# A change to a kernel

A Trainium2 kernel in raw Bass. Each change is traced through the code before it is run; then its result is given, and at the end why.

## The inputs

The reference program's inputs, by name, type and shape:

~~~text
L0_attn_x: float32 [16, 512, 128]
L0_attn_sf_w: float32 [128, 128]
L0_attn_sf_b: float32 [128]
L0_attn_mask: float32 [128, 128]
L0_attn_wq: float32 [128, 128]
L0_attn_bq: float32 [128]
L0_attn_wk: float32 [128, 128]
L0_attn_bk: float32 [128]
L0_attn_wv: float32 [128, 128]
L0_attn_bv: float32 [128]
L0_attn_wo: float32 [128, 128]
L0_attn_bo: float32 [128]
L0_attn_ff1_w: float32 [512, 128]
L0_attn_ff1_b: float32 [512]
L0_attn_ff2_w: float32 [128, 512]
L0_attn_ff2_b: float32 [128]
L0_attn_g1: float32 [128]
L0_attn_b1: float32 [128]
L0_attn_g2: float32 [128]
L0_attn_b2: float32 [128]
L0_attn_g3: float32 [128]
L0_attn_b3: float32 [128]
L0_ffn_wg: float32 [32, 128]
L0_ffn_w1: float32 [32, 128, 128]
L0_ffn_w2: float32 [32, 128, 128]
L0_ffn_w3: float32 [32, 128, 128]
L0_ffn_sw1: float32 [128, 128]
L0_ffn_sw2: float32 [128, 128]
L0_ffn_sw3: float32 [128, 128]
~~~

## The kernel

This version passes the check below. Parts that the changes do not touch are left out, as marked.

~~~python
from contextlib import ExitStack
import concourse.bass as bass
from concourse import mybir
FP32 = mybir.dt.float32
BF16 = mybir.dt.bfloat16
I32 = mybir.dt.int32
U32 = mybir.dt.uint32
ALU = mybir.AluOpType
ACT = mybir.ActivationFunctionType
AX = mybir.AxisListType.X
P = 128
NB, SEQ, D = 16, 512, 128
TILES = SEQ // P
NH, DH = 16, 8
FFC = 4
NE, TOPK, GROUPS, TOPG = 32, 4, 8, 4
GE = NE // GROUPS
# ... lines 18 to 25 stand in the diff
NS = len(PARTS_Q)
# ... lines 27 to 37 stand in the diff
        self.n = copies * r + k
        self.par = k % copies
        self.half = r + k // copies
    def shift(self, by):
        return Batch(self.r, self.k + by, self.copies)
    def live(self):
        return not isinstance(self.n, int) or 0 <= self.n < NB
def after(engine, semaphore, value):
    if isinstance(value, int) and value <= 0:
        return
    engine.wait_ge(semaphore, value)
def due(b, slot, at):
    sequence = b.shift(-(at // SLOTS))
    return sequence if at % SLOTS == slot and sequence.live() else None
# ... lines 52 to 55 left out
    for b in range(-2, NB + 4):
        iteration(Batch(0, b))
def build(nc, x, sfT, maskT, wqT, wkT, wvT, woT, ff1T, ff2T, sf_b, bq, bk, bv, bo, ff1_b, ff2_b,
# ... lines 59 to 66 stand in the diff
    y4_v = y4.rearrange("(b t p k) d -> b p t k d", p=P, t=TILES, k=TOPK)
    y4_half = y4.rearrange("(h p c) d -> h p c d", p=P, c=TILES * TOPK // 2)
    xT = nc.dram_tensor("xT", [NB, D, SEQ], FP32, kind="Internal").ap()
    with ExitStack() as ctx:
        place = ctx
        def sb(name, shape, dt=FP32):
            return place.enter_context(nc.sbuf_tensor(name, shape, dt))
        def pair(name, shape, dt=FP32):
            return [sb(f"{name}_{i}", shape, dt) for i in range(2)]
        def sem(name):
            return ctx.enter_context(nc.semaphore(name))
# ... lines 78 to 81 left out
        SW1, SW2, SW3 = sb("SW1", [P, D]), sb("SW2", [P, D]), sb("SW3", [P, D])
        SFB, BV, BO, FF2B = sb("SFB", [P, D]), sb("BV", [P, D]), sb("BO", [P, D]), sb("FF2B", [P, D])
        BQ, BK, BQS = sb("BQ", [P, 1]), sb("BK", [P, 1]), sb("BQS", [P, 1])
        G1, B1, G2, B2 = sb("G1", [P, 1]), sb("B1", [P, 1]), sb("G2", [P, 1]), sb("B2", [P, 1])
        G3, B3, FF1B = sb("G3", [P, 1]), sb("B3", [P, 1]), sb("FF1B", [P, FFC])
        IDENT = sb("IDENT", [P, P])
        CAUSAL = sb("CAUSAL", [P, 2 * P])
# ... lines 89 to 95 stand in the diff
        seq_scope = ExitStack()
        place = seq_scope
        X, X1B, XFB = pair("X", [P, TILES, D]), pair("X1B", [P, TILES, D]), pair("XFB", [P, TILES, D])
        X1 = sb("X1", [P, TILES, D])
        XM = sb("XM", [P, TILES, D])
        XS = sb("XS", [P, TILES, D])
        NORM_C, NORM_D = sb("NORM_C", [P, TILES, D]), sb("NORM_D", [P, TILES, D])
# ... lines 103 to 117 left out
        CTX, CTXT = sb("CTX", [P, TILES, D]), sb("CTXT", [P, SEQ])
        H1 = sb("H1", [P, FFC, SEQ])
        ROWS = pair("ROWS", [P, TILES, ROW])
# ... lines 121 to 137 stand in the diff
        O = ctx.enter_context(nc.psum_tensor("O", [P, 512], FP32))
        LA = ctx.enter_context(nc.psum_tensor("LA", [P, 512], FP32))
        LB = ctx.enter_context(nc.psum_tensor("LB", [P, 512], FP32))
        LC = ctx.enter_context(nc.psum_tensor("LC", [P, 512], FP32))
        first_in, qkv_in, rest_in, filled = sem("first_in"), sem("qkv_in"), sem("rest_in"), [sem(f"filled{i}") for i in range(3)]
        x_in = [sem("x_in0"), sem("x_in1")]
        stack_in = [sem("stack_in0"), sem("stack_in1")]
        rows_sent = [sem("rows_sent0"), sem("rows_sent1")]
        x2_stored = [sem("x2_stored0"), sem("x2_stored1")]
        y4_zeroed = sem("y4_zeroed")
        xT_saved = sem("xT_saved")
        tok_next = sem("tok_next")
        setup_pool, setup_dve, setup_act = sem("setup_pool"), sem("setup_dve"), sem("setup_act")
        stacks_zeroed, sfw_ready, qk_weights = sem("stacks_zeroed"), sem("sfw_ready"), sem("qk_weights")
        dve_slots = sem("dve_slots")
        (xsf_ready, n1_ready, t1_done, n1T_ready, sf_done, x1_ready, x_used, n2_ready, t2_done,
         n2T_ready, q_done, q01_ready, qr_ready, q2_ready, q3_ready, k_done, k01_ready, kr_ready, k2_ready,
         k3_ready, v_done, v_ready) = (sem(n) for n in (
# ... lines 156 to 158 left out
        aggr_done = [sem(f"aggr_done{i}") for i in range(4)]
        eps_added = [sem(f"eps_added{i}") for i in range(4)]
        rstd_ready = [sem(f"rstd_ready{i}") for i in range(4)]
        sc_ready, relu_act, relu_dve = sem("sc_ready"), sem("relu_act"), sem("relu_dve")
# ... lines 163 to 169 left out
            return ATT[hg % 2][:, :, :].rearrange("p s (k q) -> p (s k) q", k=2)[:, :, P:2 * P]
        pv_done, o_saved, ot_done, ctx_ready = sem("pv_done"), sem("o_saved"), sem("ot_done"), sem("ctx_ready")
        (ct_done, ctT_ready, wo_done, xm_ready, xs_ready, n3_ready, t3_done, n3T_ready, ff2_done,
# ... lines 173 to 184 stand in the diff
        first_sp = [(SFT[:, :], sfT), (G1[:, :], g1)]
        first_act = [(MASKT[:, :], maskT), (B1[:, :], b1), (SFB[:, :], sf_b.partition_broadcast(P))]
        qkv_sp = [(H1[:, 0, 0:D], wqT), (G2[:, :], g2), *by_side(BQ, bq), (WV[:, :], wvT)]
        qkv_act = [(H1[:, 1, 0:D], wkT), (B2[:, :], b2), *by_side(BK, bk), (BV[:, :], bv.partition_broadcast(P))]
        rest_sp = [(BO[:, :], bo.partition_broadcast(P)), (FF2B[:, :], ff2_b.partition_broadcast(P)), (WO[:, :], woT),
                   (FF1[:, :], ff1T), (G3[:, :], g3), (FF2[:, :, :], ff2T.rearrange("(c f) d -> f c d", f=P)),
                   (B3[:, :], b3), (FF1B[:, :], ff1_b), (WG[:, :], wgT), (SW1[:, :], sw1), (SW2[:, :], sw2),
# ... lines 192 to 198 stand in the diff
        seq_block = seq_scope.enter_context(nc.Block())
        @seq_block.sync
        def _(sp):
# ... lines 202 to 208 left out
            def iteration(b):
                c, e, nxt = b.shift(1), b.shift(-2), b.shift(2)
                if nxt.live() and not (isinstance(nxt.n, int) and nxt.n == 0):
                    after(sp, x_used, nxt.n - 1)
                    sp.dma_start(X[nxt.par][:, :, :], x_v[bass.ds(nxt.n, 1)].rearrange("o p t d -> (o p) t d")
                                 ).then_inc(x_in[nxt.par], 16)
                if e.live():
                    sp.wait_ge(x2_ready, e.n + 1)
                    sp.dma_start(x2_v[bass.ds(e.n, 1)].rearrange("o p t d -> (o p) t d"),
                                 ROWS[e.par][:, :, 0:D]).then_inc(x2_stored[e.par], 16)
                    sp.wait_ge(x2T_ready, e.n + 1)
                    sp.dma_start(xT[bass.ds(e.n, 1)].rearrange("o d t -> (o d) t"), X2T[:, :]).then_inc(xT_saved, 16)
                if c.live():
# ... lines 222 to 224 left out
                    for part in range(3):
                        for stack, parts, order, ready in (
# ... lines 227 to 229 left out
                            for at in range(NS):
                                if order[at] == part:
# ... lines 232 to 235 left out
                                    ).then_inc(stack_in[c.par], 16)
            run_sequences(iteration)
        @seq_block.gpsimd
        def _(pool):
            nc.gpsimd.memset(IDENT[:, :], 0.0).then_inc(setup_pool, 1)
            nc.gpsimd.memset(CAUSAL[:, :], 1.0).then_inc(setup_pool, 1)
            nc.gpsimd.memset(EARLIER[:, :], 1.0).then_inc(setup_pool, 1)
            nc.gpsimd.memset(NEGHALF[:, :], -0.5).then_inc(setup_pool, 1)
            nc.gpsimd.memset(EPS[:, :], LN_EPS).then_inc(setup_pool, 1)
            nc.gpsimd.memset(ZERO[:, :], 0.0).then_inc(setup_pool, 1)
            nc.gpsimd.memset(STEP[:, :], float(TOPK * SEQ)).then_inc(setup_pool, 1)
            nc.gpsimd.iota(IOTA_I[:, :], pattern=[[1, NE]], base=0, channel_multiplier=0).then_inc(setup_pool, 1)
            nc.gpsimd.iota(TOK_I[:, :], pattern=[[TOPK * P, CT]], base=0, channel_multiplier=TOPK).then_inc(setup_pool, 1)
            pool.wait_ge(setup_pool, 9)
            nc.gpsimd.affine_select(out=IDENT[:, :], in_=IDENT[:, :], compare_op=ALU.not_equal, fill=1.0, base=0,
                                    pattern=[[-1, P]], channel_multiplier=1).then_inc(setup_pool, 1)
# ... lines 252 to 265 stand in the diff
                pool.wait_ge(eps_added[i], b.n + 1)
                nc.gpsimd.tensor_tensor(RSTD[i][:, :], VE[i][:, :], NEGHALF[:, :], ALU.pow
                                        ).then_inc(rstd_ready[i], 1)
            def row_bc(vec):
                return vec[:, :].unsqueeze(1).to_broadcast([P, TILES, D])
            def scatter(f, at):
# ... lines 272 to 278 stand in the diff
                        pool.wait_ge(filled[f.n], 16 * NE)
                pool.indirect_dma_start(
                    out=slots[:, :], out_offset=bass.IndirectOffsetOnAxis(ap=IDX[f.par][:, tile, k:k + 1], axis=0),
                    in_=ROWS[f.par][:, tile, :], in_offset=None, bounds_check=last_slot, oob_is_err=False,
                ).then_inc(rows_sent[f.par], 16)
            def iteration(b):
                for s in range(SLOTS):
                    if c := due(b, s, POOL_AT["rstd0"]):
                        rstd(0, c)
                    if c := due(b, s, POOL_AT["xsf"]):
                        if c.n == 0:
                            pool.wait_ge(first_in, FIRST_IN)
                        pool.wait_ge(x_in[c.par], 16 * (c.half + 1))
# ... lines 292 to 322 left out
                    if d := due(b, s, POOL_AT["rstd2"]):
                        rstd(2, d)
                    if d := due(b, s, POOL_AT["xs"]):
                        pool.wait_ge(xm_ready, d.n + 1)
                        after(pool, x2_ready, d.n)
                        nc.gpsimd.tensor_tensor(XS[:, :, :], XM[:, :, :], XFB[d.par][:, :, :], ALU.add
# ... lines 329 to 360 stand in the diff
            run_sequences(iteration)
        @seq_block.vector
        def _(dve):
# ... lines 364 to 366 left out
            def set_up(n, s):
                if (n, s) == (-2, 18):
                    dve.wait_ge(first_in, FIRST_IN)
                    nc.vector.tensor_tensor(SFW[:, :], SFT[:, :], MASKT[:, :], ALU.mult).then_inc(sfw_ready, 1)
# ... lines 371 to 379 left out
                if (n, s) == (-1, 10):
                    nc.vector.memset(O[:, :], 0.0).then_inc(setup_dve, 1)
                    for i in range(2):
# ... lines 383 to 393 stand in the diff
                for t in range(TILES):
                    last = nc.vector.bn_stats(STATS[i][:, t, :], src[:, t, :])
# ... lines 396 to 423 left out
            def context(b, hg, step):
# ... lines 425 to 433 left out
                nc.vector.tensor_tensor(dst, lc[:, :, :, 0:DH],
                                        RDEN[:, :, :].unsqueeze(3).to_broadcast([P, TILES, 4, DH]),
                                        ALU.mult).then_inc(ctx_ready, 1)
                return None
            def iteration(b):
                for s in range(SLOTS):
# ... lines 440 to 442 left out
                    last, owed = None, False
                    if c := due(b, s, DVE_AT["stats0"]):
                        dve.wait_ge(x_in[c.par], 16 * (c.half + 1))
                        last = stats(0, X[c.par])
                    if c := due(b, s, DVE_AT["norm0"]):
                        after(dve, t2_done, c.n)
                        normalise(0, NORM[0], X[c.par], c).then_inc(n1_ready, 1)
                        owed, last = owed or last is not None, None
                    if c := due(b, s, DVE_AT["x1"]):
# ... lines 452 to 455 left out
                        owed, last = owed or last is not None, None
                    if c := due(b, s, DVE_AT["stats1"]):
                        dve.wait_ge(x1_ready, c.n + 1)
                        last = stats(1, X1)
                    if c := due(b, s, DVE_AT["norm1"]):
                        dve.wait_ge(t1_done, c.n + 1)
                        normalise(1, NORM[1], X1, c).then_inc(n2_ready, 1)
                        owed, last = owed or last is not None, None
                    if c := due(b, s, DVE_AT["v_out"]):
                        if c.n == 0:
                            dve.wait_ge(setup_dve, SETUP_DVE - 1)
                        dve.wait_ge(v_done, c.n + 1)
                        after(dve, pv_done, 4 * (c.n - 1))
                        nc.vector.tensor_tensor(
                            VONE[c.par][:, :, :, 0:DH], LA[:, :].rearrange("p (t h c) -> p t h c", t=TILES, h=NH),
                            BV[:, :].rearrange("p (h c) -> p h c", h=NH).unsqueeze(1).to_broadcast(
                                [P, TILES, NH, DH]), ALU.add).then_inc(v_ready, 1)
                        owed, last = owed or last is not None, None
                    for step, name in enumerate(("den", "rden", "ctx")):
                        for hg in range(4):
                            if q := due(b, s, DVE_AT[name] + 5 * hg):
                                owed, last = owed or last is not None, context(q, hg, step)
                    if d := due(b, s, DVE_AT["xm"]):
# ... lines 479 to 483 left out
                        owed, last = owed or last is not None, None
# ... lines 485 to 487 left out
                    if d := due(b, s, DVE_AT["norm2"]):
                        after(dve, t3_done, d.n)
                        normalise(2, NORM[2], XM, d).then_inc(n3_ready, 1)
                        owed, last = owed or last is not None, None
                    if d := due(b, s, DVE_AT["xf"]):
# ... lines 493 to 496 left out
                        owed, last = owed or last is not None, None
                    if e := due(b, s, DVE_AT["stats3"]):
                        dve.wait_ge(xf_ready, e.n + 1)
                        last = stats(3, XS)
                    if e := due(b, s, DVE_AT["norm3"]):
                        after(dve, rows_sent[e.par], SENT * e.half)
                        after(dve, x2_stored[e.par], 16 * e.half)
                        normalise(3, ROWS[e.par], XS, e).then_inc(x2_ready, 1)
# ... lines 505 to 510 stand in the diff
                    if e := due(b, s, DVE_AT["group_max"]):
# ... lines 512 to 598 stand in the diff
                        if q := due(b, s, DVE_AT[f"aggr{i}"]):
                            aggregate(i)
                            owed, last = owed or last is not None, None
                    if last is None and owed:
                        last = nc.vector.memset(TICK[:, :], 0.0)
                    if last is not None:
# ... lines 605 to 609 left out
        def _(act):
# ... lines 611 to 620 left out
            act.wait_ge(setup_pool, SETUP_POOL)
# ... lines 622 to 642 left out
            def iteration(b):
                for s in range(SLOTS):
                    if (b.n, s) == (0, 0):
                        act.wait_ge(setup_dve, SETUP_DVE)
# ... lines 647 to 649 left out
                    for band, e in fills.get((b.n, s), ()):
                        lo, hi = BANDS[band]
                        act.dma_start(slots_v[e, :, lo:hi, :], FILL[:, lo:hi, :]).then_inc(filled[band], 16)
# ... lines 653 to 670 left out
                    if c := due(b, s, ACT_AT["q_out"]):
# ... lines 672 to 674 left out
                        if p.live():
                            act.wait_ge(stack_in[p.par], STACKED * (p.half + 1))
# ... lines 677 to 705 left out
                    for i in range(FFC):
                        if d := due(b, s, ACT_AT["h1"][i]):
# ... lines 708 to 710 left out
                            nc.scalar.activation(H1[:, i, :], (LB, LC)[i % 2][:, :], ACT.Relu, bias=FF1B[:, i:i + 1]
                                                 ).then_inc(h1_ready, 1)
                    if e := due(b, s, ACT_AT["x2T"]):
                        act.wait_ge(t4_done, e.n + 1)
                        after(act, logits_done, e.n)
# ... lines 716 to 724 stand in the diff
            pe.wait_ge(setup_pool, SETUP_POOL)
            LA_USERS = {"t1": (n1T_ready, 1, 1), "logits": (lg_ready, 1, 1), "sf": (x1_ready, 1, 1),
                        "t2": (n2T_ready, 1, 1), "q": (q01_ready, 1, 1), "k": (k01_ready, 1, 1),
                        "v": (v_ready, 1, 1), "counts": (pos_ready, 1, 1)}
            LB_USERS = {"ct": (ctT_ready, 1, 1), "wo": (xm_ready, 1, 1),
                        "t3": (n3T_ready, 1, 1), "ff2": (xf_ready, 1, 1)}
            LC_USERS = {"t4": (x2T_ready, 1, 1)}
# ... lines 732 to 739 left out
            def bank_read(users, user, sequence):
# ... lines 741 to 743 left out
                for name in others[:1] if not isinstance(sequence.n, int) else others:
                    semaphore, counts, which = users[name]
                    count = done_before(sequence, start, start_of(name))
                    if not isinstance(count, int) or count > 0:
                        pe.wait_ge(semaphore, counts * (count - 1) + which)
# ... lines 749 to 752 left out
            def by_token(psum, srcT, weight, width):
# ... lines 754 to 757 left out
            def scores(b, s):
                hg, j = divmod(s, 5)
                if s == 0:
                    pe.wait_ge(stack_in[b.par], STACKED * (b.half + 1))
# ... lines 762 to 788 left out
            def context(b, hg, key):
                if key == 0:
                    if b.n == 0 and hg == 0:
                        pe.wait_ge(setup_dve, SETUP_DVE)
# ... lines 793 to 806 left out
            def iteration(b):
                for s in range(SLOTS):
# ... lines 809 to 817 left out
                    if c := due(b, s, PE_AT["t1"]):
                        pe.wait_ge(n1_ready, c.n + 1)
                        bank_read(LA_USERS, "t1", c)
                        transposes(LA, lambda t: NORM[0][:, t, :]).then_inc(t1_done, 1)
                    if c := due(b, s, PE_AT["sf"]):
# ... lines 823 to 826 left out
                        by_token(LA, NORMT[0], SFW[:, :], D).then_inc(sf_done, 1)
                    if c := due(b, s, PE_AT["t2"]):
                        pe.wait_ge(n2_ready, c.n + 1)
                        bank_read(LA_USERS, "t2", c)
                        transposes(LA, lambda t: NORM[1][:, t, :]).then_inc(t2_done, 1)
# ... lines 832 to 843 left out
                    if c := due(b, s, PE_AT["v"]):
                        bank_read(LA_USERS, "v", c)
                        by_token(LA, NORMT[1], WV[:, :], D).then_inc(v_done, 1)
# ... lines 847 to 850 left out
                    if d := due(b, s, PE_AT["wo"]):
# ... lines 852 to 855 left out
                        by_token(LB, CTXT, WO[:, :], D).then_inc(wo_done, 1)
# ... lines 857 to 877 left out
                    if e := due(b, s, PE_AT["t4"]):
                        pe.wait_ge(x2_ready, e.n + 1)
                        bank_read(LC_USERS, "t4", e)
                        transposes(LC, lambda t: ROWS[e.par][:, t, 0:D]).then_inc(t4_done, 1)
                    if e := due(b, s, PE_AT["logits"]):
                        pe.wait_ge(x2T_ready, e.n + 1)
                        bank_read(LA_USERS, "logits", e)
                        by_token(LA, X2T, WG[:, :], NE).then_inc(logits_done, 1)
                    if e := due(b, s, PE_AT["counts"]):
                        pe.wait_ge(sel_ready, e.n + 1)
# ... lines 888 to 895 left out
                        last.then_inc(counts_done, 1)
# ... lines 897 to 900 left out
        DEEP, YDEEP = 4, 6
        def ring(name, shape, dt=FP32, n=DEEP):
            return [sb(f"{name}_{i}", shape, dt) for i in range(n)]
# ... lines 904 to 909 stand in the diff
        Y4, RES = ring("Y4", [P, TILES, TOPK, D], FP32, YDEEP), ring("RES", [P, TILES, D], FP32, YDEEP)
        SUMS = 8
        FSTATS, FMV = ring("FSTATS", [P, TILES, 6], FP32, SUMS), ring("FMV", [P, TILES, 2], FP32, SUMS)
        FVE, FRSTD, FSHIFT = (ring(n, [P, TILES], FP32, SUMS) for n in ("FVE", "FRSTD", "FSHIFT"))
        list_in = [sem(f"list_in{i}") for i in range(DEEP)]
        shared_in = [sem("shared_in0"), sem("shared_in1")]
        scattered = [sem(f"scattered{i}") for i in range(DEEP)]
# ... lines 917 to 922 stand in the diff
            sem(n) for n in ("high_ready", "low_ready", "four_ready", "total_done", "fstats_done", "faggr_done", "feps_added",
                             "frstd_ready", "shift_ready", "res_ready"))
        SHARED = -1
        CHUNKS = []
# ... lines 927 to 930 left out
        OWN = [k for k, ch in enumerate(CHUNKS) if ch[0] != SHARED]
# ... lines 932 to 937 left out
        def _(sp):
            for i in range(2):
                sp.wait_ge(rows_sent[i], SENT * NB // 2)
                sp.wait_ge(x2_stored[i], 16 * NB // 2)
            sp.wait_ge(xT_saved, 16 * NB)
            for e in range(NE):
                q = e % DEEP
                after(sp, out_saved, (e - DEEP) * PER + 3)
                sp.dma_start(LIST[q][:, :, :], slots_v[e]).then_inc(list_in[q], 16)
# ... lines 947 to 953 left out
            for q in range(DEEP):
                sp.wait_ge(scattered[q], SCATTERED * NE // DEEP)
# ... lines 956 to 959 left out
        def _(pool):
# ... lines 961 to 974 left out
            def rstd(a):
                q = a % SUMS
                pool.wait_ge(faggr_done, a + 1)
                nc.gpsimd.tensor_tensor(FVE[q][:, :], FMV[q][:, :, 1], EPS[:, :], ALU.add).then_inc(feps_added, 1)
# ... lines 979 to 981 left out
            for b in range(NB + 3):
                if b < NB:
                    y = Y4[b % YDEEP]
                    pool.wait_ge(y_in[b % YDEEP], 16 * (b // YDEEP + 1))
                    nc.gpsimd.tensor_tensor(y[:, :, 2, :], y[:, :, 2, :], y[:, :, 3, :], ALU.add).then_inc(low_ready, 1)
# ... lines 987 to 1018 left out
        def _(dve):
            def destinations(e):
# ... lines 1021 to 1031 stand in the diff
                nc.vector.tensor_tensor(IDS[q][:, :], RANK[r][:, :], LIST[q][:, :, ID_AT], ALU.add
                                        ).then_inc(ids_ready, 1)
            def save(k):
                e, tile0, n = CHUNKS[k]
                dve.wait_ge(ffn_done, k + 1)
                src = OUT_BANK[k % 2][:, 0:n * P].rearrange("p (t d) -> p t d", d=D)
                if e == SHARED:
                    p = k // (2 * PER)
                    dve.wait_ge(shared_in[p % 2], 32 * (p // 2 + 1))
# ... lines 1041 to 1049 stand in the diff
                    destinations(e)
                dve.wait_ge(silu_done, k + 1)
                after(dve, ffn_done, k - 1)
                nc.vector.tensor_tensor(HT[k % 2][:, 0:n * P], SH[k % 2][:, 0:n * P], H3_BANK[k % 2][:, 0:n * P],
                                        ALU.mult).then_inc(ht_ready, 1)
# ... lines 1055 to 1091 left out
        def _(pe):
            def transpose(j):
                e, tile0, n = CHUNKS[OWN[j]]
                if tile0 == 0:
                    pe.wait_ge(list_in[e % DEEP], LISTED * (e // DEEP + 1))
# ... lines 1097 to 1101 left out
            def up(k):
                e, tile0, n = CHUNKS[k]
# ... lines 1104 to 1115 left out
            def down(k):
                e, tile0, n = CHUNKS[k]
# ... lines 1118 to 1172 left out
~~~

## The check

Each version is built for the chip and then run in the instruction-level simulator with its race detector on. The run must end, and the outputs must be finite and agree with the reference within bounds. A version can fail by a data race, a semaphore race, a deadlock, NaN or inf, wrong values, a read of memory that it has not written, or a refusal by the build. The simulator fills memory that was never written with NaN and refuses most reads of bytes that still belong to an earlier tile. The race detector takes semaphore waits and drains, with what follows from them, as order. Queue order serves between TensorE's matmuls and transposes, except in the row-tile case below; on another engine it does not order a compute instruction's write after an earlier compute instruction's read, whatever the distance. It also counts as data races, when nothing orders them, two engines on one PSUM bank and 32-partition quadrant, reads included; two matmuls from different row tiles of one tiling mode into one bank and quadrant; and two Pool instructions in which different Q7 cores both read or both write the same 16 partitions, the cores being counted from each operand's start partition. A wait on an engine's compute instruction covers its earlier compute instructions. Most reads of SBUF or PSUM bytes last written under another tensor's name are refused, padding included.

## Change 1, to the kernel above

~~~diff
--- before.py
+++ after.py
@@ -18,8 +18,8 @@
 NTOK = NB * SEQ
 CAP = int(1.25 * NTOK * TOPK / NE)
 CT = CAP // P
-W_AT, ID_AT = D, D + NE
-ROW = D + NE + 1
+W_AT, ID_AT, SUM_AT = D, D + NE, D + NE + 1
+ROW = D + NE + 2
 SLOTS = 20
 PARTS_Q = (0, 1, 2, 0, 1, 0)
 PARTS_K = (0, 0, 0, 1, 1, 2)
@@ -27,11 +27,12 @@
 SIDES, NH2, DEPTH_S = 2, NH // 2, 8
 DIAGONAL, WIDE, REST = (0, 2), (1, 3), 4
 LN_EPS, SUM_EPS = 1e-5, 1e-9
-PE_AT = {"t1": -18, "sf": -15, "t2": -10, "q": -9, "k": -7, "v": -5, "pv": (5, 6, 7, 7), "by_token": 9, "ct": 27, "wo": 29, "t3": 35, "ff1": (36, 37, 37, 38), "ff2": (41, 41, 42, 42), "t4": 48, "logits": 52, "counts": 67}
+PE_AT = {"t1": -18, "sf": -15, "t2": -10, "q": -9, "k": -7, "v": -5, "pv": (5, 6, 7, 7), "by_token": 9, "ct": 27, "wo": 29, "t3": 35, "ff1": (36, 37, 37, 38), "ff2": (41, 41, 42, 42), "t4": 48, "logits": 52, "counts": 66}
 ACT_AT = {"n1T": -18, "n2T": -10, "q_out": -9, "k_out": -7, "q_part2": -7, "k_part2": -6, "save": 6, "ctT": 28, "n3T": 35, "h1": (36, 37, 37, 38), "x2T": 48, "exp": 55}
-DVE_AT = {"stats0": -23, "aggr0": -22, "norm0": -19, "x1": -15, "stats1": -14, "aggr1": -13, "norm1": -11, "v_out": -3, "den": 9, "rden": 10, "ctx": 11, "xm": 29, "stats2": 31, "aggr2": 32, "norm2": 34, "xf": 42, "stats3": 43, "aggr3": 45, "norm3": 47, "lg": 52, "group_max": 53, "group_top": 54, "group_idx": 55, "ex_sum": 56, "rz": 57, "group_eq": 56, "group_left": 57, "masked": 58, "top": 59, "top_idx": 60, "top_eq": 61, "sel": 64, "pos": 68, "weight_sum": 68, "over": 69, "rws": 70, "chosen": 71, "slots8": 72, "idx": 73}
-POOL_AT = {"xsf": -21, "rstd0": -22, "rstd1": -12, "x1b": -8, "xfb": -8, "q_less1": -8, "k_less1": -6, "q_less2": -6, "k_less2": -5, "rstd2": 32, "xs": 31, "rstd3": 46, "exs": 54, "sw": 58, "wm": 67, "row": 71, "scatter": (73, 74, 74, 75, 77, 77, 78, 78, 78, 79, 80, 81, 82, 83, 84, 85)}
-FAR = 65536.0
+DVE_AT = {"stats0": -23, "aggr0": -22, "norm0": -19, "x1": -15, "stats1": -14, "aggr1": -13, "norm1": -11, "v_out": -3, "den": 9, "rden": 10, "ctx": 11, "xm": 29, "stats2": 31, "aggr2": 32, "norm2": 34, "xf": 42, "stats3": 43, "aggr3": 45, "norm3": 47, "lg": 52, "group_max": 53, "group_top": 54, "group_four": 55, "group_mark": 56, "group_left": 57, "masked": 58, "top": 59, "top_four": 60, "top_mark": 61, "sel": 62, "weight_sum": 63, "row": 64, "pos": 67, "carry": 68, "slots8": 68, "idx": 69}
+POOL_AT = {"xsf": -21, "rstd0": -22, "rstd1": -12, "x1b": -8, "xfb": -8, "q_less1": -8, "k_less1": -6, "q_less2": -6, "k_less2": -5, "rstd2": 32, "xs": 31, "rstd3": 46, "row": 69, "scatter": (73, 74, 74, 75, 77, 77, 78, 78, 78, 79, 80, 81, 82, 83, 84, 85)}
+TAKEN_MARK = float(2 ** 22)
+OUT_OF_REACH = 3e38
 class Batch:
     def __init__(self, r, k, copies=2):
         self.r, self.k, self.copies = r, k, copies
@@ -59,8 +60,8 @@
           g1, b1, g2, b2, g3, b3, wgT, w1, w2, w3, sw1, sw2, sw3, out):
     x_v = x.rearrange("b (t p) d -> b p t d", p=P)
     out_v = out.rearrange("b (t p) d -> b p t d", p=P)
-    slots = nc.dram_tensor("slots", [NE * CAP, ROW], FP32, kind="Internal").ap()
-    slots_v = slots.rearrange("(e c p) r -> e p c r", p=P, c=CT)
+    slots = nc.dram_tensor("slots", [NE * NTOK, ROW], FP32, kind="Internal").ap()
+    slots_v = slots.rearrange("(e n p) r -> e p n r", e=NE, p=P)[:, :, 0:CT, :]
     x2 = nc.dram_tensor("x2", [NTOK, D], FP32, kind="Internal").ap()
     x2_v = x2.rearrange("(b t p) d -> b p t d", p=P, t=TILES)
     y4 = nc.dram_tensor("y4", [NTOK * TOPK, D], FP32, kind="Internal").ap()
@@ -89,7 +90,7 @@
         EARLIER, ALLONE = sb("EARLIER", [P, P], BF16), sb("ALLONE", [P, P], BF16)
         NEGHALF, EPS, ZERO, STEP = (sb(n, [P, TILES]) for n in ("NEGHALF", "EPS", "ZERO", "STEP"))
         IOTA_I = sb("IOTA_I", [P, NE], I32)
-        IOTA_E, SLOT0 = sb("IOTA_E", [P, NE]), sb("SLOT0", [P, NE])
+        IOTA_E = sb("IOTA_E", [P, NE])
         TOK_I, TOK = sb("TOK_I", [P, CT], I32), sb("TOK", [P, CT])
         FILL = sb("FILL", [P, CT, ROW])
         TICK, WARM = sb("TICK", [P, 1]), sb("WARM", [P, TILES])
@@ -121,17 +122,15 @@
         X2T = sb("X2T", [P, SEQ])
         LG, ML = sb("LG", [P, TILES, NE]), sb("ML", [P, TILES, NE])
         GM, GM8 = sb("GM", [P, TILES, GROUPS]), sb("GM8", [P, TILES, 8])
-        GI, IX = sb("GI", [P, TILES, 8], U32), sb("IX", [P, TILES, 8], U32)
-        RMAX, ZSUM, RZ = sb("RMAX", [P, TILES]), sb("ZSUM", [P, TILES]), sb("RZ", [P, TILES])
-        NEG, LEFT = sb("NEG", [P, TILES * GROUPS, TOPG]), sb("LEFT", [P, TILES * GROUPS])
+        GR, KG = sb("GR", [P, TILES, GROUPS]), sb("KG", [P, TILES, GROUPS])
+        RMAX, NRMAX = sb("RMAX", [P, TILES]), sb("NRMAX", [P, TILES])
         M8 = sb("M8", [P, TILES, 8])
-        EQE = sb("EQE", [P, TILES, NE, TOPK])
+        MR = sb("MR", [P, TILES, NE])
         SEL = sb("SEL", [P, TILES + 1, NE], BF16)
-        UNSEL = sb("UNSEL", [P, TILES, NE])
-        EXS, EX, SW, WM = (sb(n, [P, TILES, NE]) for n in ("EXS", "EX", "SW", "WM"))
-        WS, WSE, RWS = sb("WS", [P, TILES]), sb("WSE", [P, TILES]), sb("RWS", [P, TILES])
-        POS, PB, OVER, PO, PV = (sb(n, [P, TILES, NE]) for n in ("POS", "PB", "OVER", "PO", "PV"))
-        CARRY, TOTAL = sb("CARRY", [P, NE]), sb("TOTAL", [P, NE])
+        EXWM, ZW = sb("EXWM", [P, 2, TILES, NE]), sb("ZW", [P, 2, TILES])
+        EX, WM = EXWM[:, 0, :, :], EXWM[:, 1, :, :]
+        PB = sb("PB", [P, TILES, NE])
+        CARRY = sb("CARRY", [P, NE])
         D8 = sb("D8", [P, TILES, 8])
         IDX = pair("IDX", [P, TILES, TOPK], I32)
         SC = ctx.enter_context(nc.psum_tensor("SC", [P, 4, 512], FP32))
@@ -173,12 +172,10 @@
          xf_ready) = (sem(n) for n in ("ct_done", "ctT_ready", "wo_done", "xm_ready", "xs_ready", "n3_ready",
                                        "t3_done", "n3T_ready", "ff2_done", "xf_ready"))
         ff1_done, h1_ready = sem("ff1_done"), sem("h1_ready")
-        (x2_ready, t4_done, x2T_ready, logits_done, lg_ready, rmax_ready, exs_ready, ex_ready, rz_ready,
-         sw_ready, sel_ready, wm_ready, counts_done, pos_ready, carry_ready, rws_ready, row_ready,
-         idx_ready) = (sem(n) for n in (
-            "x2_ready", "t4_done", "x2T_ready", "logits_done", "lg_ready", "rmax_ready", "exs_ready", "ex_ready",
-            "rz_ready", "sw_ready", "sel_ready", "wm_ready", "counts_done", "pos_ready", "carry_ready",
-            "rws_ready", "row_ready", "idx_ready"))
+        (x2_ready, t4_done, x2T_ready, logits_done, lg_ready, nrmax_ready, ex_ready, sel_ready, counts_done,
+         pos_ready, row_ready, id_ready, idx_ready) = (sem(n) for n in (
+            "x2_ready", "t4_done", "x2T_ready", "logits_done", "lg_ready", "nrmax_ready", "ex_ready", "sel_ready",
+            "counts_done", "pos_ready", "row_ready", "id_ready", "idx_ready"))
         def by_side(dst, src):
             return [(dst[SIDES * 32 * i:SIDES * 32 * (i + 1), :],
                      src.rearrange("(d h i) o -> i d h o", d=DH, i=SIDES)[i]) for i in range(SIDES)]
@@ -192,7 +189,7 @@
                    (SW3[:, :], sw3)]
         FIRST_IN, QKV_IN = 16 * len(first_sp + first_act), 16 * len(qkv_sp + qkv_act)
         REST_IN = 16 * len(rest_sp)
-        SETUP_POOL, SETUP_DVE = 15, 7
+        SETUP_POOL, SETUP_DVE = 16, 7
         BANDS = ((0, TILES), (TILES, 2 * TILES), (2 * TILES, CT))
         STACKED = 16 * 2 * NS
         SENT = 16 * TILES * TOPK
@@ -252,14 +249,15 @@
             causal2 = CAUSAL[:, :].rearrange("p (a q) -> p a q", a=2)
             nc.gpsimd.affine_select(out=causal2, in_=causal2, compare_op=ALU.is_ge, fill=0.0, base=0,
                                     pattern=[[0, 2], [1, P]], channel_multiplier=-1).then_inc(setup_pool, 1)
-            nc.gpsimd.affine_select(out=EARLIER[:, :], in_=EARLIER[:, :], compare_op=ALU.is_gt, fill=0.0, base=0,
+            nc.gpsimd.affine_select(out=EARLIER[:, :], in_=EARLIER[:, :], compare_op=ALU.is_ge, fill=0.0, base=0,
                                     pattern=[[1, P]], channel_multiplier=-1).then_inc(setup_pool, 1)
             nc.gpsimd.tensor_copy(IOTA_E[:, :], IOTA_I[:, :]).then_inc(setup_pool, 1)
             nc.gpsimd.tensor_copy(TOK[:, :], TOK_I[:, :]).then_inc(setup_pool, 1)
             pool.wait_ge(setup_pool, 14)
-            nc.gpsimd.tensor_scalar(SLOT0[:, :], IOTA_E[:, :], float(CAP), 1.0, ALU.mult, ALU.add
-                                    ).then_inc(setup_pool, 1)
-            last_slot = pool.to_reg(NE * CAP - 1)
+            nc.gpsimd.affine_select(out=EARLIER[:, :], in_=EARLIER[:, :], compare_op=ALU.not_equal, fill=TAKEN_MARK, base=0,
+                                    pattern=[[-1, P]], channel_multiplier=1).then_inc(setup_pool, 1)
+            nc.gpsimd.tensor_scalar(CARRY[:, :], IOTA_E[:, :], float(NTOK), None, ALU.mult).then_inc(setup_pool, 1)
+            last_slot = pool.to_reg(NE * NTOK - 1)
             def rstd(i, b):
                 pool.wait_ge(aggr_done[i], b.n + 1)
                 nc.gpsimd.tensor_tensor(VE[i][:, :], MV[i][:, :, 1], EPS[:, :], ALU.add).then_inc(eps_added[i], 1)
@@ -272,7 +270,8 @@
                 tile, k = divmod(at, TOPK)
                 if at == 0:
                     pool.wait_ge(idx_ready, f.n + 1)
-                    pool.wait_ge(row_ready, 3 * (f.n + 1))
+                    pool.wait_ge(row_ready, f.n + 1)
+                    pool.wait_ge(id_ready, f.n + 1)
                     nc.gpsimd.tensor_tensor(TOK[:, 0:TILES], TOK[:, 0:TILES], STEP[:, :], ALU.add
                                             ).then_inc(tok_next, 1)
                     if f.n < len(BANDS):
@@ -329,32 +328,13 @@
                                                 ).then_inc(xs_ready, 1)
                     if e := due(b, s, POOL_AT["rstd3"]):
                         rstd(3, e)
-                    if e := due(b, s, POOL_AT["exs"]):
-                        pool.wait_ge(rmax_ready, e.n + 1)
-                        nc.gpsimd.tensor_tensor(EXS[:, :, :], LG[:, :, :],
-                                                RMAX[:, :].unsqueeze(2).to_broadcast([P, TILES, NE]),
-                                                ALU.subtract).then_inc(exs_ready, 1)
-                    if e := due(b, s, POOL_AT["sw"]):
-                        pool.wait_ge(rz_ready, e.n + 1)
-                        nc.gpsimd.tensor_tensor(SW[:, :, :], EX[:, :, :],
-                                                RZ[:, :].unsqueeze(2).to_broadcast([P, TILES, NE]),
-                                                ALU.mult).then_inc(sw_ready, 1)
-                    if e := due(b, s, POOL_AT["wm"]):
-                        pool.wait_ge(sel_ready, e.n + 1)
-                        pool.wait_ge(sw_ready, e.n + 1)
-                        nc.gpsimd.tensor_tensor(WM[:, :, :], SW[:, :, :], SEL[:, 0:TILES, :], ALU.mult
-                                                ).then_inc(wm_ready, 1)
                     if f := due(b, s, POOL_AT["row"]):
-                        pool.wait_ge(rws_ready, f.n + 1)
-                        nc.gpsimd.tensor_tensor(ROWS[f.par][:, :, W_AT:W_AT + NE], WM[:, :, :],
-                                                RWS[:, :].unsqueeze(2).to_broadcast([P, TILES, NE]),
-                                                ALU.mult).then_inc(row_ready, 1)
-                        pool.wait_ge(row_ready, 3 * f.n + 1)
-                        nc.gpsimd.tensor_tensor(ROWS[f.par][:, :, W_AT:W_AT + NE], ROWS[f.par][:, :, W_AT:W_AT + NE],
-                                                UNSEL[:, :, :], ALU.add).then_inc(row_ready, 1)
                         after(pool, tok_next, f.n)
+                        p = f.shift(-2)
+                        if p.live():
+                            pool.wait_ge(rows_sent[p.par], SENT * (p.half + 1))
                         nc.gpsimd.tensor_tensor(ROWS[f.par][:, :, ID_AT], TOK[:, 0:TILES], ZERO[:, :], ALU.add
-                                                ).then_inc(row_ready, 1)
+                                                ).then_inc(id_ready, 1)
                     for at in range(TILES * TOPK):
                         if f := due(b, s, POOL_AT["scatter"][at]):
                             scatter(f, at)
@@ -383,11 +363,11 @@
                         nc.vector.memset(VONE[i][:, :, :, DH:DH + 1], 1.0).then_inc(setup_dve, 1)
                     nc.vector.memset(ALLONE[:, :], 1.0).then_inc(setup_dve, 1)
                     nc.vector.memset(SEL[:, :, :], 0.0).then_inc(setup_dve, 1)
-                    nc.vector.memset(CARRY[:, :], 0.0).then_inc(setup_dve, 1)
                     nc.vector.memset(FILL[:, :, :], 0.0).then_inc(stacks_zeroed, 1)
                 if (n, s) == (-1, 18):
                     dve.wait_ge(stacks_zeroed, 5)
                     dve.wait_ge(setup_pool, SETUP_POOL)
+                    nc.vector.memset(FILL[:, :, SUM_AT], 1.0).then_inc(setup_dve, 1)
                     nc.vector.tensor_scalar(FILL[:, :, ID_AT], TOK[:, :], float(TOPK * NTOK), None, ALU.add
                                             ).then_inc(setup_dve, 1)
             def stats(i, src):
@@ -505,6 +485,7 @@
                         owed, last = owed or last is not None, None
                     if e := due(b, s, DVE_AT["lg"]):
                         dve.wait_ge(logits_done, e.n + 1)
+                        after(dve, ex_ready, e.n)
                         nc.vector.tensor_copy(LG[:, :, :], LA[:, 0:TILES * NE].rearrange(
                             "p (t e) -> p t e", t=TILES)).then_inc(lg_ready, 1)
                         owed, last = owed or last is not None, None
@@ -512,87 +493,67 @@
                         dve.wait_ge(lg_ready, e.n + 1)
                         nc.vector.tensor_reduce(GM[:, :, :], LG[:, :, :].rearrange(
                             "p t (g m) -> p (t g) m", g=GROUPS), AX, ALU.max)
-                        after(dve, exs_ready, e.n)
-                        nc.vector.tensor_reduce(RMAX[:, :], LG[:, :, :], AX, ALU.max
-                                                       ).then_inc(rmax_ready, 1)
-                        owed, last = owed or last is not None, None
+                        last = nc.vector.tensor_reduce(RMAX[:, :], LG[:, :, :], AX, ALU.max)
                     if e := due(b, s, DVE_AT["group_top"]):
-                        dve.wait_ge(rmax_ready, e.n + 1)
                         for t in range(TILES):
-                            last = nc.vector.max(GM8[:, t, :], GM[:, t, :])
-                    if e := due(b, s, DVE_AT["group_idx"]):
+                            nc.vector.max(GM8[:, t, :], GM[:, t, :])
+                        after(dve, ex_ready, e.n)
+                        nc.vector.tensor_scalar(NRMAX[:, :], RMAX[:, :], -1.0, None, ALU.mult).then_inc(nrmax_ready, 1)
+                        owed, last = True, None
+                    if e := due(b, s, DVE_AT["group_four"]):
+                        last = nc.vector.memset(GM8[:, :, TOPG:8], OUT_OF_REACH)
+                    if e := due(b, s, DVE_AT["group_mark"]):
                         for t in range(TILES):
-                            last = nc.vector.max_index(GI[:, t, :], GM8[:, t, :], GM[:, t, :])
-                    if e := due(b, s, DVE_AT["ex_sum"]):
-                        dve.wait_ge(ex_ready, e.n + 1)
-                        last = nc.vector.tensor_reduce(ZSUM[:, :], EX[:, :, :], AX, ALU.add)
-                    if e := due(b, s, DVE_AT["group_eq"]):
+                            last = nc.vector.match_replace(GR[:, t, :], GM8[:, t, :], GM[:, t, :], OUT_OF_REACH)
+                    if e := due(b, s, DVE_AT["group_left"]):
+                        last = nc.vector.tensor_scalar(KG[:, :, :], GR[:, :, :], OUT_OF_REACH, -1e30, ALU.is_lt, ALU.mult)
+                    if e := due(b, s, DVE_AT["masked"]):
                         last = nc.vector.tensor_tensor(
-                            NEG[:, :, :].rearrange("p (t g) m -> p t g m", t=TILES),
-                            GI[:, :, 0:TOPG].unsqueeze(2).to_broadcast([P, TILES, GROUPS, TOPG]),
-                            IOTA_E[:, 0:GROUPS].unsqueeze(1).unsqueeze(3).to_broadcast([P, TILES, GROUPS, TOPG]),
-                            ALU.not_equal)
-                    if e := due(b, s, DVE_AT["rz"]):
-                        after(dve, sw_ready, e.n)
-                        nc.vector.reciprocal(RZ[:, :], ZSUM[:, :]).then_inc(rz_ready, 1)
-                        owed, last = owed or last is not None, None
-                    if e := due(b, s, DVE_AT["group_left"]):
-                        last = nc.vector.tensor_reduce(LEFT[:, :], NEG[:, :, :], AX, ALU.min)
-                    if e := due(b, s, DVE_AT["masked"]):
-                        last = nc.vector.scalar_tensor_tensor(
-                            out=ML[:, :, :].rearrange("p t (g m) -> p (t g) m", g=GROUPS),
-                            in0=LEFT[:, :].unsqueeze(2).to_broadcast([P, TILES * GROUPS, GE]), scalar=-1e30,
-                            in1=LG[:, :, :].rearrange("p t (g m) -> p (t g) m", g=GROUPS),
-                            op0=ALU.mult, op1=ALU.add)
+                            ML[:, :, :].rearrange("p t (g m) -> p (t g) m", g=GROUPS),
+                            KG[:, :, :].rearrange("p t g -> p (t g)").unsqueeze(2).to_broadcast([P, TILES * GROUPS, GE]),
+                            LG[:, :, :].rearrange("p t (g m) -> p (t g) m", g=GROUPS), ALU.add)
                     if e := due(b, s, DVE_AT["top"]):
                         for t in range(TILES):
                             last = nc.vector.max(M8[:, t, :], ML[:, t, :])
-                    if e := due(b, s, DVE_AT["top_idx"]):
+                    if e := due(b, s, DVE_AT["top_four"]):
+                        last = nc.vector.memset(M8[:, :, TOPK:8], OUT_OF_REACH)
+                    if e := due(b, s, DVE_AT["top_mark"]):
                         for t in range(TILES):
-                            last = nc.vector.max_index(IX[:, t, :], M8[:, t, :], ML[:, t, :])
-                    if e := due(b, s, DVE_AT["top_eq"]):
-                        for t in range(TILES):
-                            last = nc.vector.tensor_tensor(
-                                EQE[:, t, :, :],
-                                IX[:, t, 0:TOPK].unsqueeze(1).to_broadcast([P, NE, TOPK]),
-                                IOTA_E[:, :].unsqueeze(2).to_broadcast([P, NE, TOPK]), ALU.is_equal)
+                            last = nc.vector.match_replace(MR[:, t, :], M8[:, t, :], ML[:, t, :], OUT_OF_REACH)
                     if e := due(b, s, DVE_AT["sel"]):
-                        after(dve, row_ready, 3 * e.n)
                         after(dve, counts_done, e.n)
-                        nc.vector.tensor_reduce(SEL[:, 0:TILES, :], EQE[:, :, :, :], AX, ALU.max
-                                                       ).then_inc(sel_ready, 1)
+                        nc.vector.tensor_scalar(SEL[:, 0:TILES, :], MR[:, :, :], OUT_OF_REACH, None, ALU.is_ge
+                                                ).then_inc(sel_ready, 1)
+                        dve.wait_ge(ex_ready, e.n + 1)
+                        last = nc.vector.scalar_tensor_tensor(out=WM, in0=MR[:, :, :], scalar=OUT_OF_REACH, in1=EX,
+                                                              op0=ALU.is_ge, op1=ALU.mult)
+                    if e := due(b, s, DVE_AT["weight_sum"]):
+                        nc.vector.tensor_reduce(ZW[:, :, :], EXWM[:, :, :, :], AX, ALU.add)
+                        last = nc.vector.scalar_tensor_tensor(
+                            out=ROWS[e.par][:, :, W_AT:W_AT + NE], in0=MR[:, :, :], scalar=OUT_OF_REACH, in1=WM,
+                            op0=ALU.is_lt, op1=ALU.subtract)
+                    if e := due(b, s, DVE_AT["row"]):
+                        nc.vector.scalar_tensor_tensor(
+                            out=ROWS[e.par][:, :, SUM_AT], in0=ZW[:, 0, :], scalar=SUM_EPS, in1=ZW[:, 1, :],
+                            op0=ALU.mult, op1=ALU.add).then_inc(row_ready, 1)
                         owed, last = owed or last is not None, None
                     if f := due(b, s, DVE_AT["pos"]):
                         dve.wait_ge(counts_done, f.n + 1)
-                        nc.vector.tensor_tensor(
-                            POS[:, :, :], LA[:, 0:TILES * NE].rearrange("p (t e) -> p t e", t=TILES),
+                        if f.n == 0:
+                            dve.wait_ge(setup_pool, SETUP_POOL)
+                        last = nc.vector.tensor_tensor(
+                            PB[:, :, :], LA[:, 0:TILES * NE].rearrange("p (t e) -> p t e", t=TILES),
                             CARRY[:, :].unsqueeze(1).to_broadcast([P, TILES, NE]), ALU.add)
-                        nc.vector.tensor_copy(TOTAL[:, :], LA[:, TILES * NE:(TILES + 1) * NE]).then_inc(pos_ready, 1)
+                    if f := due(b, s, DVE_AT["carry"]):
+                        nc.vector.tensor_tensor(CARRY[:, :], LA[:, TILES * NE:(TILES + 1) * NE], CARRY[:, :], ALU.add
+                                                ).then_inc(pos_ready, 1)
                         owed, last = owed or last is not None, None
-                    if f := due(b, s, DVE_AT["weight_sum"]):
-                        dve.wait_ge(wm_ready, f.n + 1)
-                        nc.vector.tensor_scalar(UNSEL[:, :, :], SEL[:, 0:TILES, :], 1.0, None, ALU.subtract)
-                        last = nc.vector.tensor_reduce(WS[:, :], WM[:, :, :], AX, ALU.add)
-                    if f := due(b, s, DVE_AT["over"]):
-                        dve.wait_ge(pos_ready, f.n + 1)
-                        nc.vector.tensor_tensor(CARRY[:, :], CARRY[:, :], TOTAL[:, :], ALU.add)
-                        nc.vector.tensor_scalar(WSE[:, :], WS[:, :], SUM_EPS, None, ALU.add)
-                        nc.vector.tensor_scalar(OVER[:, :, :], POS[:, :, :], float(CAP), FAR, ALU.is_ge, ALU.mult)
-                        last = nc.vector.tensor_tensor(PB[:, :, :], POS[:, :, :],
-                                                       SLOT0[:, :].unsqueeze(1).to_broadcast([P, TILES, NE]),
-                                                       ALU.add)
-                    if f := due(b, s, DVE_AT["rws"]):
-                        after(dve, row_ready, 3 * f.n)
-                        nc.vector.reciprocal(RWS[:, :], WSE[:, :]).then_inc(rws_ready, 1)
-                        last = nc.vector.tensor_tensor(PO[:, :, :], PB[:, :, :], OVER[:, :, :], ALU.add)
-                    if f := due(b, s, DVE_AT["chosen"]):
-                        dve.wait_ge(sel_ready, f.n + 1)
-                        last = nc.vector.tensor_tensor(PV[:, :, :], PO[:, :, :], SEL[:, 0:TILES, :], ALU.mult)
                     if f := due(b, s, DVE_AT["slots8"]):
                         for t in range(TILES):
-                            last = nc.vector.max(D8[:, t, :], PV[:, t, :])
+                            last = nc.vector.max(D8[:, t, :], PB[:, t, :])
                     if f := due(b, s, DVE_AT["idx"]):
-                        nc.vector.tensor_scalar(IDX[f.par][:, :, :], D8[:, :, 0:TOPK], 1.0, None,
+                        after(dve, rows_sent[f.par], SENT * f.half)
+                        nc.vector.tensor_scalar(IDX[f.par][:, :, :], D8[:, :, 0:TOPK], TAKEN_MARK, None,
                                                        ALU.subtract).then_inc(idx_ready, 1)
                         owed, last = owed or last is not None, None
                     for i in range(4):
@@ -716,9 +677,11 @@
                         after(act, xT_saved, 16 * e.n)
                         nc.scalar.copy(X2T[:, :], LC[:, :]).then_inc(x2T_ready, 1)
                     if e := due(b, s, ACT_AT["exp"]):
-                        act.wait_ge(exs_ready, e.n + 1)
-                        after(act, sw_ready, e.n)
-                        nc.scalar.activation(EX[:, :, :], EXS[:, :, :], ACT.Exp).then_inc(ex_ready, 1)
+                        act.wait_ge(nrmax_ready, e.n + 1)
+                        after(act, row_ready, e.n)
+                        for t in range(TILES):
+                            last = nc.scalar.activation(EX[:, t, :], LG[:, t, :], ACT.Exp, bias=NRMAX[:, t:t + 1])
+                        last.then_inc(ex_ready, 1)
             run_sequences(iteration)
         @seq_block.tensor
         def _(pe):
@@ -904,6 +867,7 @@
         W1, W2, W3 = ring("W1", [P, D]), ring("W2", [P, D]), ring("W3", [P, D])
         LIST, OUTB = ring("LIST", [P, CT, ROW]), ring("OUTB", [P, CT, D])
         TAKEN, RANK, IDS = ring("TAKEN", [P, CT, NE], FP32, 2), ring("RANK", [P, CT], FP32, 2), ring("IDS", [P, CT], I32)
+        RSUM, WT = ring("RSUM", [P, CT], FP32, 2), ring("WT", [P, CT])
         XE, SH, HT = pair("XE", [P, SEQ]), pair("SH", [P, SEQ]), pair("HT", [P, SEQ])
         XSH, X2B = pair("XSH", [P, SEQ]), pair("X2B", [P, TILES, D])
         ZX = sb("ZX", [P, NB, TILES, D])
@@ -917,6 +881,7 @@
         (tr_done, xe_ready, h_done, silu_done, ht_ready, ffn_done, out_saved, taken_ready, rank_ready, ids_ready) = (
             sem(n) for n in ("tr_done", "xe_ready", "h_done", "silu_done", "ht_ready", "ffn_done", "out_saved",
                              "taken_ready", "rank_ready", "ids_ready"))
+        rsum_ready, wt_ready = sem("rsum_ready"), sem("wt_ready")
         y_in = [sem(f"y_in{i}") for i in range(YDEEP)]
         out_stored = [sem(f"out_stored{i}") for i in range(YDEEP)]
         (high_ready, low_ready, four_ready, total_done, fstats_done, faggr_done, feps_added, frstd_ready, shift_ready, res_ready) = (
@@ -1021,11 +986,15 @@
                 q, r, later = e % DEEP, e % 2, NE - 1 - e
                 dve.wait_ge(list_in[q], LISTED * (e // DEEP + 1))
                 after(dve, scattered[q], SCATTERED * (e // DEEP))
+                nc.vector.reciprocal(RSUM[r][:, :], LIST[q][:, :, SUM_AT]).then_inc(rsum_ready, 1)
+                dve.wait_ge(rsum_ready, e + 1)
+                nc.vector.scalar_tensor_tensor(out=WT[q][:, :], in0=LIST[q][:, :, W_AT + e], scalar=-1.0,
+                                               in1=RSUM[r][:, :], op0=ALU.mult, op1=ALU.mult).then_inc(wt_ready, 1)
                 if later == 0:
                     nc.vector.tensor_copy(IDS[q][:, :], LIST[q][:, :, ID_AT]).then_inc(ids_ready, 1)
                     return
                 nc.vector.tensor_scalar(TAKEN[r][:, :, 0:later], LIST[q][:, :, W_AT + e + 1:W_AT + NE], 0.0, None,
-                                        ALU.is_ge).then_inc(taken_ready, 1)
+                                        ALU.is_le).then_inc(taken_ready, 1)
                 dve.wait_ge(taken_ready, e + 1)
                 nc.vector.tensor_reduce(RANK[r][:, :], TAKEN[r][:, :, 0:later], AX, ALU.add).then_inc(rank_ready, 1)
                 dve.wait_ge(rank_ready, e + 1)
@@ -1041,9 +1010,10 @@
                     nc.vector.tensor_tensor(ZX[:, p, tile0:tile0 + n, :], src, X2B[p % 2][:, tile0:tile0 + n, :],
                                             ALU.add).then_inc(out_saved, 1)
                 else:
+                    dve.wait_ge(wt_ready, e + 1)
                     nc.vector.tensor_tensor(
                         OUTB[e % DEEP][:, tile0:tile0 + n, :], src,
-                        LIST[e % DEEP][:, tile0:tile0 + n, W_AT + e].unsqueeze(2).to_broadcast([P, n, D]), ALU.mult
+                        WT[e % DEEP][:, tile0:tile0 + n].unsqueeze(2).to_broadcast([P, n, D]), ALU.mult
                     ).then_inc(out_saved, 1)
             for k, (e, tile0, n) in enumerate(CHUNKS):
                 if e != SHARED and tile0 == 0:
~~~

### Trace

1. The hunks, in the diff's order.
 - Constants: `SUM_AT` is added, `ROW` 161 to 162, slot tables changed, `FAR` replaced by `TAKEN_MARK` and `OUT_OF_REACH`.
 - DRAM: `slots` grows to `NE * NTOK` rows; `slots_v` takes the first `CT` blocks of each expert.
 - SBUF: `SLOT0`, `GI`, `IX`, `EQE`, `POS` and others go; `GR`, `KG`, `MR`, `EXWM`, `ZW`, `NRMAX` come.
 - Semaphores: five intermediate routing semaphores and `carry_ready` and `rws_ready` go; `nrmax_ready`, `id_ready` come. `SETUP_POOL` 15 to 16, `SETUP_DVE` stays 7.
 - Pool setup: `EARLIER` gets a marked diagonal; `CARRY` is initialised on Pool.
 - Pool loop: `exs`, `sw`, `wm` go; `row` writes only the id column. `scatter` waits on `row_ready` and `id_ready`.
 - DVE setup: the `CARRY` memset goes from slot (-1, 10); a `FILL[:, :, SUM_AT]` memset is added at (-1, 18).
 - DVE routing is rewritten with `match_replace`; ACT exponentiates per tile with bias `NRMAX`.
 - Second phase: `RSUM`, `WT`, `rsum_ready`, `wt_ready`; `TAKEN` uses `is_le`; `save` multiplies by `WT`.

2. Position arithmetic. `EARLIER` is 1 for q >= p, then the diagonal becomes 2^22, exact in BF16. A chosen entry gets 2^22 + earlier count + carry. With `CARRY` starting at e*8192, the largest is below 2^22 + 32*8192 = 4456448, under 2^24, so FP32 holds it exactly. Unchosen entries stay below 262145, so the top four of `PB` are the chosen experts and subtracting `TAKEN_MARK` gives the row. `last_slot` is 262143. A position of 1280 or more within an expert is written but lies outside `slots_v`, so it is dropped as before. This closes.

3. Weights. Selected columns hold -WM, unselected 1, fill rows 0; `is_le` 0 counts the same set as the old `is_ge` 0 did. `SUM_AT` holds SUM_EPS*Z + sum of WM, and `WT` is -(-WM)/that, which equals the old normalised weight. Fill rows need a nonzero divisor, and the new memset of 1.0 supplies it. The values agree.

4. `setup_pool`. Nine first instructions, IDENT 10, CAUSAL 11, EARLIER 12, IOTA_E 13, TOK 14; `pool.wait_ge(setup_pool, 14)`; the second EARLIER select is 15 and CARRY 16. `SETUP_POOL` is 16, and the in-place select follows the wait on 14. It closes. The first DVE read of `CARRY` has `dve.wait_ge(setup_pool, SETUP_POOL)` for f.n == 0.

5. `setup_dve`, before the change. At (-1, 10): O gives 1, VONE two more (3), ALLONE 4, SEL 5, CARRY 6. At (-1, 18): the FILL id column gives 7. That sum equals `SETUP_DVE = 7`.
 After the change, at (-1, 10): O 1, VONE 3, ALLONE 4, SEL 5. The FILL zeroing increments `stacks_zeroed`, not `setup_dve`. At (-1, 18): the `SUM_AT` memset gives 6 and the id column 7. The total is unchanged, but the sixth increment has moved from slot 10 to slot 18. Does any wait depend on where the sixth falls?

6. The waits on `setup_dve`. ACT waits for 7 at (0, 0) and PE for 7 at its first `context`; the total still serves those. DVE itself has, under `v_out`:
 `if c.n == 0: dve.wait_ge(setup_dve, SETUP_DVE - 1)`, that is, a wait for 6.
 `DVE_AT["v_out"]` is -3. In `due`, -3 // 20 is -1 and -3 % 20 is 17, so the sequence is b.shift(1) and the slot is 17. Sequence 0 therefore comes up at b = -1, s = 17. The lines printed in `iteration` walk `for s in range(SLOTS)` in ascending order.
 Before the change, 6 was reached by the slot 10 instructions, all issued before slot 17. After it, the queue has issued only five increments when slot 17 arrives. The sixth stands behind the wait, in slot 18 of the same queue. The Vector queue is strict FIFO according to the Trainium skill's page "TensorE: Matmul & The Clock Gate", so nothing behind the wait can run ahead of it.

7. Could another increment supply the sixth? The DVE `set_up` lines before (-1, 10) are partly left out, as is the call to `set_up` in the slot loop. The printed increments of the old code already total 7, exactly the constant on which ACT and PE wait, so an unseen extra one would make the old `SETUP_DVE` cover less than the whole setup. The comparison `(n, s) == (-1, 18)` takes a slot number, so the call belongs to the slot walk and cannot issue slot 18's work in slot 17. No other engine's printed code increments `setup_dve`. The wait for 6 is not met.

8. What stops behind it. DVE never reaches the `v_ready` increment of sequence 0, nor the FILL memsets. ACT then waits at (0, 0) for `setup_dve` 7. Every engine depends on those two, so the run stops. No timing changes this: the wait and its increment are in one queue in the wrong order.

9. Remaining places, briefly.
 - `EX`: ACT waits `row_ready` e.n before overwriting; DVE's reads at slots 62 and 63 precede the row increment. `LG` is rewritten only after `ex_ready` e.n. Both close.
 - LA bank: `pos` and `carry` read it at 67 and 68, and `pos_ready` now follows the second read, so "counts" still has a release.
 - `ROWS` weight columns: the writes at 63 and 64 follow `norm3` at 47, which waits for `rows_sent` and `x2_stored`; the id column has its own `rows_sent` wait on Pool.
 - `IDX` gets a wait on `rows_sent` before reuse.
 - `RSUM`/`WT`: the reciprocal is followed by `dve.wait_ge(rsum_ready, e + 1)`, and `WT[q]` reuse after DEEP experts sits behind `after(dve, scattered[q], SCATTERED * (e // DEEP))`, each ring entry being read by `save`, also on DVE. The remaining orders there rest on lines left out.
 - New operands are FP32 in SBUF, or one PSUM input with one SBUF input (`PB`, `CARRY`), which is legal; `EARLIER` and `SEL` are BF16 on both matmul sides.

10. Weighing. The routing arithmetic holds and no illegal operand was found. The setup count fault is met in iteration -1, before the first sequence's routing, and on every schedule: DVE waits for `setup_dve` 6 while the sixth increment is one slot later in its own queue. Forecast: a deadlock, found by the build or by a simulator that stops.

Verdict before the run: it deadlocks (chance of passing: 3 in 100).

### Result

The version deadlocked.

~~~text
DeadlockException: Deadlock detected!
simulate(): machine quiescent with 23 timeline(s) still parked — deadlock:
  Core 0: DVE waits for an instruction of its own.
  Core 0: DVE is stuck at I-1494 (EventSemaphore, just before kernel.py:449): setup_dve (Sem118) is 5 and must be
~~~

## Trying a fix

Steps 5 to 7 found this: DVE is stuck with `setup_dve` at 5, and the message is cut before the wanted value, 6 by `SETUP_DVE - 1` under `v_out`. The repair must make that wait count the five slot-10 increments, leaving both `FILL` columns at slot 18.

~~~diff
--- before.py
+++ after.py
@@ -444,5 +444,5 @@
                     if c := due(b, s, DVE_AT["v_out"]):
                         if c.n == 0:
-                            dve.wait_ge(setup_dve, SETUP_DVE - 1)
+                            dve.wait_ge(setup_dve, SETUP_DVE - 2)
                         dve.wait_ge(v_done, c.n + 1)
                         after(dve, pv_done, 4 * (c.n - 1))
~~~

The wait becomes 5, which `O`, two `VONE` columns, `ALLONE` and `SEL` supply before slot 17. Increments 6 and 7 are ordered after it, so no semaphore race arises, and ACT and PE still wait for 7. The risk is a fault hidden so far: the new routing, including the `OUT_OF_REACH` comparisons, and the second phase have not run. Their traced orders and values close, so a pass is likelier than not. Chance of passing: 83 in 100.

The patched version passed the check.

The pass confirms that a wait for 5 lets setup and both phases run to their end; the patched version was not run on a chip. The patch cures the fault and gives up neither an overlap nor a part of the change. One correction: "Their traced orders and values close" says more than step 9, where the remaining orders "rest on lines left out".

## Why change 1 failed

The rule comes from the code: a wait placed ahead of the increment it needs, in the same engine's stream, can never be met. Before the change, `nc.vector.memset(CARRY[:, :], 0.0)` at `(-1, 10)` made the sixth increment ahead of slot 17.

A chip would hang too (not run): the Trainium skill's page "Debugging Trainium Hangs" names unsatisfiable semaphore waits as a cause of hangs.

The trace in hindsight. The forecast was right, and steps 5 and 6 decided it.

Step 8 is partly false: "nor the FILL memsets". The zeroing `nc.vector.memset(FILL[:, :, :], 0.0)` stands at `(-1, 10)` and is issued before the stuck wait; of the printed `FILL` writes, the `SUM_AT` memset and the id-column write at `(-1, 18)` are the ones not reached.

Step 7 rested partly on left-out `set_up` lines and the left-out call; the value 5 settles that no unseen increment helps. Step 9's remark on the remaining orders rested on left-out lines. The trace named no second fault, and the pass of the patched version fits that.

To carry over. When a change moves one setup increment to a later slot but keeps the total, check every wait on an intermediate value such as `SETUP_DVE - 1`, and count what its own engine has issued before it.
